# A change to a kernel

A Trainium2 kernel in raw Bass. Each change is traced through the code before it is run; then its result is given, and at the end why.

## The inputs

From the reference program:

~~~python
kernel_name = 'mk_conv_preact_d2_conv_nchw512_r4_e65bf3'
~~~

The reference program's inputs, by name, type and shape:

~~~text
x: float32 [32, 128, 56, 56]
L0_conv_w_offset: float32 [3, 1, 3]
L0_conv_w_deform: float32 [1, 1, 3]
L0_conv_b_deform: float32 [1]
L1_conv_k1_w: float32 [64, 128]
L1_conv_k1_b: float32 [64]
L1_conv_k1_g: float32 [64]
L1_conv_k1_be: float32 [64]
L1_conv_k1_m: float32 [64]
L1_conv_k1_v: float32 [64]
L1_conv_k2_w: float32 [64, 64]
L1_conv_k2_b: float32 [64]
L1_conv_k2_g: float32 [64]
L1_conv_k2_be: float32 [64]
L1_conv_k2_m: float32 [64]
L1_conv_k2_v: float32 [64]
L1_conv_q1_w: float32 [64, 128]
L1_conv_q1_b: float32 [64]
L1_conv_q1_g: float32 [64]
L1_conv_q1_be: float32 [64]
L1_conv_q1_m: float32 [64]
L1_conv_q1_v: float32 [64]
L1_conv_q2_w: float32 [64, 64]
L1_conv_q2_b: float32 [64]
L1_conv_q2_g: float32 [64]
L1_conv_q2_be: float32 [64]
L1_conv_q2_m: float32 [64]
L1_conv_q2_v: float32 [64]
L1_conv_v_w: float32 [64, 128]
L1_conv_v_b: float32 [64]
L1_conv_w_w: float32 [128, 64]
L1_conv_w_b: float32 [128]
~~~

## The kernel

This version passes the check below. Parts that the changes do not touch are left out, as marked.

~~~python
from contextlib import ExitStack
import concourse.bass as bass
from concourse import mybir
F32 = mybir.dt.float32
F32R = mybir.dt.float32r
I32 = mybir.dt.int32
ALU = mybir.AluOpType
ACT = mybir.ActivationFunctionType
P = 128
NIMG = 32
ROUND = 4
ROUNDS = (NIMG - 4) // ROUND
H = W = 56
HALO = 4
HD = 64
GN = 4
EPS = 1e-5
NEG = -1e30
LN3 = 1.0986122886681098
TAPS = 3
UNITS = 7
STRIPS = 7
SIDE = 8
UPIX = SIDE * SIDE
SPIX = UNITS * UPIX
CHUNKS = 8
BLOCKS = 8
PROWS = H + 2 * HALO
BPIX = PROWS * SIDE
PAIRS = 4
KEYS = 4 * UPIX
TILES = 25
BATCH = 448
RAWPIX = PROWS * W
RAWS = 4
RING = 5
EPAIRS = (TILES + 1) // 2
ESTRIPS = 4
BTYPES = 5
SCALE, TRANSPOSE, CONTEXT, FINAL = 1, 3, 5, 6
G_SLOT = [-11, -6, -4, 1, 3, 7, 10]
V_SLOT = [-8, -7, -4, -1, 3, 6, 10, 13]
CH = dict(stats=5, aggr=10, c1=11, d1=12, c2=14, d3=15, p3=15, c3=19, d4=20, a4=21, p4=21, d6=24,
          a6=24, d7=25, p7=25, c4=26, d9=27, p9=28, c5=29, d11=30, p11=30, pw=32, c6=33, d13=34,
          pb=36)
CHAIN_READS = ((2, "d1"), (4, "d3"), (7, "d4"), (11, "d9"), (13, "d11"), (16, "d13"))
STATS_PER_SLOT = 2
N_DG, N_PG, N_CG, N_AG = 16, 33 + 4 + 9, 6, 4
def half_tile(h):
    return divmod(h, UNITS)
def last_tile(s):
    return (UNITS * s + UNITS - 1) // 2
# ... lines 53 to 55 left out
    def __init__(self, offset, register=None):
        self.offset, self.register = offset, register
    def __add__(self, n):
        return Image(self.offset + n, self.register)
    def exists(self):
        return self.register is not None or 0 <= self.offset < NIMG
    def parity(self):
        return self.offset % 2
    def index(self):
        return self.offset if self.register is None else self.register * ROUND + self.offset
class Event:
    def __init__(self, sem, per, step=1):
        self.sem, self.per, self.step = sem, per, step
        self.before, self.here = 0, 0
    def next(self, n=1):
        self.here += n
        return self.sem
    def count(self, m, k):
        return max(0, m.offset // self.step * self.per + k - self.before)
    def end_part(self, rounds):
        self.before += self.here * rounds
        self.here = 0
def lagged(n, t, lag):
    return (n, t - lag) if t >= lag else (n + -1, t - lag + TILES)
def slots(first, last, drain=0, register=None):
# ... lines 81 to 85 left out
def build(nc, x, par, w1, w2, wv, wo, bo, bv, wg, out):
    with ExitStack() as ctx:
        def sb(name, shape, dt=F32):
            return ctx.enter_context(nc.sbuf_tensor(name, shape, dt))
        def sem(name):
            return ctx.enter_context(nc.semaphore(name))
        ident = sb("ident", [P, P])
        ones = sb("ones", [P, P])
        group_avg = sb("group_avg", [P, P])
        band = sb("band", [P, TAPS, P])
        conv = sb("conv", [P, TAPS, P])
        iota_i = sb("iota_i", [P, P], I32)
        iota_f = sb("iota_f", [P, P])
        base_i = sb("base_i", [P, TAPS], I32)
        base_f = sb("base_f", [P, TAPS])
        mhalf = sb("mhalf", [P, 2])
        mask = sb("mask", [P, 2, 2, SIDE, SIDE])
        edge = sb("edge", [P, 2, 2, SIDE, SIDE])
        inside = sb("inside", [P, 3, 3])
        edge_in = sb("edge_in", [P, 2, 2])
        par_s = sb("par_s", [P, 2, 5])
        bn_s = sb("bn_s", [P, 2])
        bn_t = sb("bn_t", [P, 2])
        bn_w = sb("bn_w", [P, 4, 2])
        w1_s = sb("w1_s", [P, P])
        w2_s = sb("w2_s", [P, P])
        wv_s = sb("wv_s", [P, P])
        wo_s = sb("wo_s", [P, P])
        bo_s = sb("bo_s", [P, 1])
        bv_s = sb("bv_s", [P, 1])
        wg_s = sb("wg_s", [P, 13])
        nbd = sb("nbd", [P, 1])
        w1T = sb("w1T", [P, P])
        w2T = sb("w2T", [P, P])
        woT = sb("woT", [P, P])
        wvoT = sb("wvoT", [P, P])
        bv_row = sb("bv_row", [P, P])
        wobv = sb("wobv", [P, P])
        raw = sb("raw", [P, RAWS, RAWPIX])
        xb = sb("xb", [P, PAIRS, CHUNKS, 2, UPIX])
# ... lines 126 to 135 left out
        qq = sb("qq", [P, TILES, P])
        kk = sb("kk", [P, BLOCKS, BPIX])
# ... lines 138 to 141 left out
        zs = sb("zs", [P, RING])
        rz = sb("rz", [P, RING])
        eT = sb("eT", [P, ESTRIPS * UNITS * 2 * UPIX])
        stats = sb("stats", [P, UNITS, 6])
# ... lines 146 to 149 left out
        diag = sb("diag", [P, P])
        pooled_row = sb("pooled_row", [P, P])
        junk = sb("junk", [P, P])
        ps_s = [ctx.enter_context(nc.psum_tensor(f"ps_s{i}", [P, 512], F32)) for i in range(2)]
        ps_t = [ctx.enter_context(nc.psum_tensor(f"ps_t{i}", [P, 512], F32)) for i in range(2)]
        ps_o = [ctx.enter_context(nc.psum_tensor(f"ps_o{i}", [P, 512], F32)) for i in range(2)]
        ps_p = ctx.enter_context(nc.psum_tensor("ps_p", [P, 512], F32))
        ps_v = ctx.enter_context(nc.psum_tensor("ps_v", [P, 512], F32))
# ... lines 158 to 160 left out
        in_par, in_w = sem("in_par"), sem("in_w")
        g_const = sem("g_const")
        g_bn = sem("g_bn")
        g_mask = sem("g_mask")
        v_zero = sem("v_zero")
        v_w = sem("v_w")
        t_w = sem("t_w")
        t_vo = sem("t_vo")
        v_tab = sem("v_tab")
        v_edge = sem("v_edge")
        copied = sem("copied")
        N_ID = 2
        N_BAND = N_ID + 1 + 3 + 4
        with nc.Block() as block:
            @block.sync
            def _(sp):
                sp.dma_start(par_s[:], par.rearrange("p (a b) -> p a b", a=2)).then_inc(in_par, 16)
                sp.dma_start(wg_s[:], wg.partition_broadcast(P)).then_inc(in_par, 16)
                sp.wait_ge(v_zero, 1)
                for s, d in ((w1_s[:], w1), (w2_s[0:HD, 0:HD], w2[0:HD, :]), (w2_s[HD:P, HD:P], w2[HD:P, :]), (wv_s[:], wv), (wo_s[:], wo), (bo_s[:], bo), (bv_s[:], bv)):
                    sp.dma_start(s, d).then_inc(in_w, 16)
                sp.wait_ge(g_mask, 1)
                sp.dma_start(mask[HD:P].rearrange("p a b c d -> p (a b c d)"),
                             mask[0:HD].rearrange("p a b c d -> p (a b c d)")).then_inc(copied, 16)
                sp.wait_ge(copied, 16)
            @block.gpsimd
            def _(gp):
                n = [0]
                def done(instruction):
                    n[0] += 1
                    instruction.then_inc(g_const, 1)
                    gp.wait_ge(g_const, n[0])
                done(gp.memset(ident[:], 0.0))
                done(gp.affine_select(out=ident[:], in_=ident[:], compare_op=ALU.not_equal, fill=1.0,
                                      base=0, pattern=[[-1, P]], channel_multiplier=1))
                done(gp.memset(ones[:], 1.0))
                g3 = group_avg[:].rearrange("p (a b) -> p a b", b=GN)
                done(gp.memset(group_avg[:], 1.0 / GN))
                done(gp.affine_select(out=g3, in_=g3, compare_op=ALU.is_ge, fill=0.0, base=0,
                                      pattern=[[-GN, P // GN], [0, GN]], channel_multiplier=1))
                done(gp.affine_select(out=g3, in_=g3, compare_op=ALU.is_ge, fill=0.0, base=GN - 1,
                                      pattern=[[GN, P // GN], [0, GN]], channel_multiplier=-1))
                done(gp.memset(band[:], 0.0))
                for j in range(TAPS):
                    done(gp.affine_select(out=band[:, j, :], in_=band[:, j, :], compare_op=ALU.not_equal,
                                          fill=1.0, base=1 - j, pattern=[[-1, P]], channel_multiplier=1))
                assert n[0] == N_BAND
                gp.wait_ge(in_par, 32)
                k = [0]
                def bn(instruction):
                    k[0] += 1
                    instruction.then_inc(g_bn, 1)
                    gp.wait_ge(g_bn, k[0])
                bn(gp.memset(mhalf[:], -0.5))
                bn(gp.tensor_scalar(bn_w[:, 0, :], par_s[:, :, 4], EPS, None, ALU.add))
                bn(gp.tensor_tensor(bn_w[:, 1, :], bn_w[:, 0, :], mhalf[:], ALU.pow))
                bn(gp.tensor_tensor(bn_w[:, 2, :], bn_w[:, 1, :], bn_w[:, 1, :], ALU.mult))
                bn(gp.tensor_tensor(bn_w[:, 2, :], bn_w[:, 2, :], bn_w[:, 0, :], ALU.mult))
                bn(gp.tensor_scalar(bn_w[:, 2, :], bn_w[:, 2, :], -0.5, 1.5, ALU.mult, ALU.add))
                bn(gp.tensor_tensor(bn_w[:, 1, :], bn_w[:, 1, :], bn_w[:, 2, :], ALU.mult))
                bn(gp.tensor_tensor(bn_s[:], bn_w[:, 1, :], par_s[:, :, 1], ALU.mult))
                bn(gp.tensor_tensor(bn_w[:, 3, :], par_s[:, :, 0], par_s[:, :, 3], ALU.subtract))
                bn(gp.tensor_tensor(bn_w[:, 3, :], bn_w[:, 3, :], bn_s[:], ALU.mult))
                bn(gp.tensor_tensor(bn_t[:], bn_w[:, 3, :], par_s[:, :, 2], ALU.add))
                bn(gp.tensor_scalar(nbd[:], wg_s[:, 12:13], -1.0, None, ALU.mult))
                done(gp.iota(iota_i[:], pattern=[[1, P]], base=0, channel_multiplier=0))
                done(gp.tensor_copy(iota_f[:], iota_i[:]))
                done(gp.iota(base_i[:], pattern=[[1, TAPS]], base=-1, channel_multiplier=1))
                done(gp.tensor_copy(base_f[:], base_i[:]))
                done(gp.memset(mask[:], NEG))
                taps = {(i * d, j * d) for d in (1, 2, 4) for i in (-1, 0, 1) for j in (-1, 0, 1)}
                for dr, dc in sorted(taps):
                    for half in range(2):
                        first = max(0, HALO + dc - SIDE * half)
                        last = min(SIDE, HALO + dc + SIDE - SIDE * half)
                        if first >= last:
                            continue
                        for i in range(2):
                            m = mask[0:HD, i, half, :, first:last]
                            done(gp.affine_select(out=m, in_=m, compare_op=ALU.not_equal,
                                                  fill=LN3 if dr == dc == 0 else 0.0,
                                                  base=SIDE * (HALO + dr - SIDE * i) - (SIDE * half + first - HALO - dc),
                                                  pattern=[[-SIDE, SIDE], [-1, last - first]],
                                                  channel_multiplier=1))
                gp.memset(zs[:], 1.0).then_inc(g_mask, 1)
            @block.vector
            def _(dve):
                nc.vector.memset(w2_s[:], 0.0).then_inc(v_zero, 1)
                nc.vector.memset(raw[:], 0.0)
                nc.vector.memset(xb[:], 0.0)
                nc.vector.memset(kk[:], 0.0)
                nc.vector.memset(qq[:], 0.0)
                nc.vector.memset(edge[:, 0], 0.0)
                nc.vector.memset(edge[:, 1], 1.0)
                nc.vector.memset(inside[:], 1.0).then_inc(v_edge, 1)
                dve.wait_ge(g_const, N_ID)
                dve.wait_ge(v_edge, 1)
                flat = junk[:].rearrange("p (h r c) -> p h r c", h=2, r=SIDE)
                eye = ident[:].rearrange("p (h r c) -> p h r c", h=2, r=SIDE)
                n = 1
                for k, (hs, rs, cs) in enumerate(((slice(0, 1), slice(0, SIDE), slice(0, HALO)),
                                                  (slice(1, 2), slice(0, SIDE), slice(HALO, SIDE)),
                                                  (slice(0, 2), slice(0, HALO), slice(0, SIDE)),
                                                  (slice(0, 2), slice(HALO, SIDE), slice(0, SIDE)))):
                    nc.vector.memset(junk[:], 1.0).then_inc(v_edge, 1)
                    dve.wait_ge(v_edge, n + 1)
                    nc.vector.memset(flat[:, hs, rs, cs], 0.0).then_inc(v_edge, 1)
                    dve.wait_ge(v_edge, n + 2)
                    nc.vector.scalar_tensor_tensor(diag[:], junk[:], 1.0, ident[:], ALU.mult, ALU.mult,
                                                   accum_out=edge_in[:, k // 2, k % 2:k % 2 + 1]).then_inc(v_edge, 1)
                    dve.wait_ge(v_edge, n + 3)
                    n += 3
                for r in range(3):
                    for c in range(3):
                        row = edge_in[:, 1, r // 2:r // 2 + 1]
                        column = edge_in[:, 0, c // 2:c // 2 + 1]
                        if r != 1 and c != 1:
                            nc.vector.tensor_tensor(inside[:, c, r:r + 1], row, column, ALU.mult).then_inc(v_edge, 1)
                            n += 1
                        elif r != 1 or c != 1:
                            nc.vector.tensor_copy(inside[:, c, r:r + 1], row if r != 1 else column).then_inc(v_edge, 1)
                            n += 1
                dve.wait_ge(v_edge, n)
                dve.wait_ge(g_bn, 12)
                dve.wait_ge(in_w, 7 * 16)
                nc.vector.tensor_scalar(w1_s[:], w1_s[:], bn_s[:, 0:1], None, ALU.mult).then_inc(v_w, 1)
                nc.vector.tensor_scalar(w2_s[:], w2_s[:], bn_s[:, 1:2], None, ALU.mult).then_inc(v_w, 1)
                dve.wait_ge(g_const, N_BAND)
                nc.vector.tensor_scalar(bv_row[:], ones[:], bv_s[:, 0:1], None, ALU.mult).then_inc(v_w, 1)
                for k in range(TAPS):
                    nc.vector.tensor_scalar(conv[:, k, :], band[:, 0, :], wg_s[:, 3 * k:3 * k + 1], None,
                                            ALU.mult).then_inc(v_w, 1)
                for j in (1, 2):
                    dve.wait_ge(v_w, 3 + 3 * j)
                    for k in range(TAPS):
                        nc.vector.scalar_tensor_tensor(conv[:, k, :], band[:, j, :],
                                                       wg_s[:, 3 * k + j:3 * k + j + 1], conv[:, k, :],
                                                       ALU.mult, ALU.add).then_inc(v_w, 1)
                dve.wait_ge(t_w, 1)
                nc.vector.tensor_copy(w1T[:], ps_p[:, 0:P]).then_inc(v_tab, 1)
                nc.vector.tensor_copy(w2T[:], ps_p[:, P:2 * P]).then_inc(v_tab, 1)
                nc.vector.tensor_copy(woT[:], ps_p[:, 2 * P:3 * P]).then_inc(v_tab, 1)
                dve.wait_ge(t_vo, 1)
                nc.vector.tensor_copy(wvoT[:], ps_v[:, 0:P]).then_inc(v_tab, 1)
                nc.vector.tensor_copy(wobv[:], ps_v[:, P:2 * P]).then_inc(v_tab, 1)
                dve.wait_ge(v_tab, 5)
            @block.tensor
            def _(pe):
                pe.wait_ge(g_const, N_ID)
                pe.wait_ge(v_w, 3)
                nc.tensor.transpose(ps_p[:, 0:P], w1_s[:], ident[:])
                nc.tensor.transpose(ps_p[:, P:2 * P], w2_s[:], ident[:])
                nc.tensor.transpose(ps_p[:, 2 * P:3 * P], wo_s[:], ident[:]).then_inc(t_w, 1)
                pe.wait_ge(v_tab, 3)
                nc.tensor.matmul(ps_v[:, 0:P], wv_s[0:HD, :], woT[0:HD, :], start=True, stop=True)
                nc.tensor.matmul(ps_v[:, P:2 * P], bv_row[0:HD, :], woT[0:HD, :], start=True,
                                 stop=True).then_inc(t_vo, 1)
        events = []
# ... lines 319 to 321 left out
        x_in = [event("x_in0", 16, 2), event("x_in1", 16, 2)]
# ... lines 323 to 342 left out
        bs_done = event("bs_done", UNITS)
        dg, pg, cg, ag = event("dg", N_DG), event("pg", N_PG), event("cg", N_CG), event("ag", N_AG)
        K_COPIES = [1, 1, 3, 1, 3, 1, 3]
# ... lines 346 to 351 left out
        def chain_at(n, t):
            for m, rel in ((n + 2, t), (n + 1, t + TILES)):
# ... lines 354 to 357 left out
        X_A, X_B, Y_A, Y_B = 24, 28, 32, 36
        def col(c, n=1):
            return g1[:, c:c + n]
        def images(first, last, drain=0, register=None):
            with nc.Block() as block:
                @block.sync
                def _(sp):
                    def load(m):
                        sp.wait_ge(stored[m.parity()].sem, stored[m.parity()].count(m + -4, 16))
                        sp.wait_ge(x_in[m.parity()].sem, x_in[m.parity()].count(m + -2, 16))
                        sp.dma_start(raw[:, m.offset % RAWS, HALO * W:(HALO + H) * W],
                                     x[m.index(), :, :]).then_inc(x_in[m.parity()].next(16), 16)
# ... lines 370 to 392 left out
                    def slot(n, t):
                        if t == 0 and (n + 2).exists():
                            load(n + 2)
                        m, k = lagged(n, t, FINAL)
# ... lines 397 to 410 left out
                def _(pe):
# ... lines 412 to 490 left out
                    def chain(m, at):
# ... lines 492 to 498 left out
                        def avg(k, src, ready, to):
                            pe.wait_ge(dg.sem, dg.count(m, ready))
                            nc.tensor.matmul(ps_v[:, to:to + 1], group_avg[:], src, start=True,
                                             stop=True).then_inc(cg.next(), 1)
                        if at == CH["c1"]:
                            avg(1, st[:, 0:1], 1, 0)
# ... lines 505 to 516 left out
                        if at == CH["c6"]:
# ... lines 518 to 520 left out
                            nc.tensor.matmul(ps_v[:, 2 * P:3 * P], ones[:], xb_diag[:], start=True,
                                             stop=True).then_inc(cg.next(), 1)
                    def slot(n, t):
                        if n.exists():
# ... lines 525 to 544 left out
                def _(act):
                    def exponentials(n, t):
# ... lines 547 to 605 left out
                def _(gp):
                    def chain(m, at):
                        def steps(first, *instructions):
                            for i, make in enumerate(instructions):
                                gp.wait_ge(pg.sem, pg.count(m, first + i))
# ... lines 611 to 691 left out
                    def slot(n, t):
                        for m, at in chain_at(n, t):
                            chain(m, at)
                        for m, rel in items_at(n, t):
                            for b in range(BLOCKS):
                                if rel == V_SLOT[b // 2 * 2] - 4 + b % 2:
                                    spread(m, b)
# ... lines 699 to 701 left out
                def _(dve):
                    def masked(n, t):
# ... lines 704 to 727 left out
                    def keys(m, g):
                        dve.wait_ge(qk_ps.sem, qk_ps.count(m, g + 1))
# ... lines 730 to 747 left out
                    def chain(m, at):
                        def step(k, instruction):
                            instruction.then_inc(dg.next(), 1)
                            dve.wait_ge(dg.sem, dg.count(m, k))
                        i = (at - CH["stats"]) * STATS_PER_SLOT
                        if i == 0:
                            dve.wait_ge(x_in[m.parity()].sem, x_in[m.parity()].count(m, 16))
                            dve.wait_ge(dg.sem, dg.count(m + -1, 1))
                        if 0 <= i < UNITS:
                            for u in range(i, min(i + STATS_PER_SLOT, UNITS)):
                                first = HALO * W + BATCH * u
                                nc.vector.bn_stats(stats[:, u, :], raw[:, m.offset % RAWS, first:first + BATCH]
                                                   ).then_inc(bs_done.next(), 1)
# ... lines 761 to 802 left out
                    def slot(n, t):
                        m, k = lagged(n, t, SCALE)
# ... lines 805 to 825 left out
        def restart(rounds=1):
            for ev in events:
                ev.end_part(rounds)
            with nc.Block() as block:
                @block.gpsimd
                def _(gp):
                    gp.sem_clear(range(events[0].sem.num, events[-1].sem.num + 1))
        images(-2, 1)
        restart()
        with nc.Fori(0, ROUNDS) as i:
            images(2, 1 + ROUND, register=i)
            restart(ROUNDS)
        images(NIMG - 2, NIMG - 1, drain=FINAL + 1)
def kernel(**inputs):
# ... lines 840 to 861 left out
    args = [nc.dram_tensor(k, t.shape, _mybir.dt.from_np(t.dtype), kind="ExternalInput").ap()
            for k, t in arrays.items()]
    args.append(nc.dram_tensor("out_0_dram", (NIMG, P, H * W), _mybir.dt.float32, kind="ExternalOutput").ap())
# ... lines 865 to 868 left out
~~~

## The check

Each version is built for the chip and then run in the instruction-level simulator with its race detector on. The run must end, and the outputs must be finite and agree with the reference within bounds. A version can fail by a data race, a semaphore race, a deadlock, NaN or inf, wrong values, a read of memory that it has not written, or a refusal by the build. The simulator fills memory that was never written with NaN and refuses most reads of bytes that still belong to an earlier tile.

## Change 1, to the kernel above

~~~diff
--- before.py
+++ after.py
@@ -40,11 +40,12 @@
 SCALE, TRANSPOSE, CONTEXT, FINAL = 1, 3, 5, 6
 G_SLOT = [-11, -6, -4, 1, 3, 7, 10]
 V_SLOT = [-8, -7, -4, -1, 3, 6, 10, 13]
-CH = dict(stats=5, aggr=10, c1=11, d1=12, c2=14, d3=15, p3=15, c3=19, d4=20, a4=21, p4=21, d6=24,
+STATS = {-11: (0, 1), 0: (2, 3), 7: (4, 5), 8: (6,)}
+LOAD = 10
+CH = dict(aggr=10, c1=11, d1=12, c2=14, d3=15, p3=15, c3=19, d4=20, a4=21, p4=21, d6=24,
           a6=24, d7=25, p7=25, c4=26, d9=27, p9=28, c5=29, d11=30, p11=30, pw=32, c6=33, d13=34,
           pb=36)
 CHAIN_READS = ((2, "d1"), (4, "d3"), (7, "d4"), (11, "d9"), (13, "d11"), (16, "d13"))
-STATS_PER_SLOT = 2
 N_DG, N_PG, N_CG, N_AG = 16, 33 + 4 + 9, 6, 4
 def half_tile(h):
     return divmod(h, UNITS)
@@ -99,8 +100,14 @@
         base_i = sb("base_i", [P, TAPS], I32)
         base_f = sb("base_f", [P, TAPS])
         mhalf = sb("mhalf", [P, 2])
+        zero = sb("zero", [P, 1])
+        where = sb("where", [P, 4])
+        apart = sb("apart", [P, 2, 16])
+        square = sb("square", [P, 2, 16])
+        none = sb("none", [P, 2, 16])
+        within = sb("within", [P, 2, 16])
+        cells = sb("cells", [P, 4, KEYS])
         mask = sb("mask", [P, 2, 2, SIDE, SIDE])
-        edge = sb("edge", [P, 2, 2, SIDE, SIDE])
         inside = sb("inside", [P, 3, 3])
         edge_in = sb("edge_in", [P, 2, 2])
         par_s = sb("par_s", [P, 2, 5])
@@ -161,160 +168,18 @@
         in_par, in_w = sem("in_par"), sem("in_w")
         g_const = sem("g_const")
         g_bn = sem("g_bn")
-        g_mask = sem("g_mask")
+        g_zs = sem("g_zs")
+        v_mask = sem("v_mask")
+        a_zero = sem("a_zero")
         v_zero = sem("v_zero")
         v_w = sem("v_w")
         t_w = sem("t_w")
         t_vo = sem("t_vo")
         v_tab = sem("v_tab")
         v_edge = sem("v_edge")
-        copied = sem("copied")
         N_ID = 2
-        N_BAND = N_ID + 1 + 3 + 4
-        with nc.Block() as block:
-            @block.sync
-            def _(sp):
-                sp.dma_start(par_s[:], par.rearrange("p (a b) -> p a b", a=2)).then_inc(in_par, 16)
-                sp.dma_start(wg_s[:], wg.partition_broadcast(P)).then_inc(in_par, 16)
-                sp.wait_ge(v_zero, 1)
-                for s, d in ((w1_s[:], w1), (w2_s[0:HD, 0:HD], w2[0:HD, :]), (w2_s[HD:P, HD:P], w2[HD:P, :]), (wv_s[:], wv), (wo_s[:], wo), (bo_s[:], bo), (bv_s[:], bv)):
-                    sp.dma_start(s, d).then_inc(in_w, 16)
-                sp.wait_ge(g_mask, 1)
-                sp.dma_start(mask[HD:P].rearrange("p a b c d -> p (a b c d)"),
-                             mask[0:HD].rearrange("p a b c d -> p (a b c d)")).then_inc(copied, 16)
-                sp.wait_ge(copied, 16)
-            @block.gpsimd
-            def _(gp):
-                n = [0]
-                def done(instruction):
-                    n[0] += 1
-                    instruction.then_inc(g_const, 1)
-                    gp.wait_ge(g_const, n[0])
-                done(gp.memset(ident[:], 0.0))
-                done(gp.affine_select(out=ident[:], in_=ident[:], compare_op=ALU.not_equal, fill=1.0,
-                                      base=0, pattern=[[-1, P]], channel_multiplier=1))
-                done(gp.memset(ones[:], 1.0))
-                g3 = group_avg[:].rearrange("p (a b) -> p a b", b=GN)
-                done(gp.memset(group_avg[:], 1.0 / GN))
-                done(gp.affine_select(out=g3, in_=g3, compare_op=ALU.is_ge, fill=0.0, base=0,
-                                      pattern=[[-GN, P // GN], [0, GN]], channel_multiplier=1))
-                done(gp.affine_select(out=g3, in_=g3, compare_op=ALU.is_ge, fill=0.0, base=GN - 1,
-                                      pattern=[[GN, P // GN], [0, GN]], channel_multiplier=-1))
-                done(gp.memset(band[:], 0.0))
-                for j in range(TAPS):
-                    done(gp.affine_select(out=band[:, j, :], in_=band[:, j, :], compare_op=ALU.not_equal,
-                                          fill=1.0, base=1 - j, pattern=[[-1, P]], channel_multiplier=1))
-                assert n[0] == N_BAND
-                gp.wait_ge(in_par, 32)
-                k = [0]
-                def bn(instruction):
-                    k[0] += 1
-                    instruction.then_inc(g_bn, 1)
-                    gp.wait_ge(g_bn, k[0])
-                bn(gp.memset(mhalf[:], -0.5))
-                bn(gp.tensor_scalar(bn_w[:, 0, :], par_s[:, :, 4], EPS, None, ALU.add))
-                bn(gp.tensor_tensor(bn_w[:, 1, :], bn_w[:, 0, :], mhalf[:], ALU.pow))
-                bn(gp.tensor_tensor(bn_w[:, 2, :], bn_w[:, 1, :], bn_w[:, 1, :], ALU.mult))
-                bn(gp.tensor_tensor(bn_w[:, 2, :], bn_w[:, 2, :], bn_w[:, 0, :], ALU.mult))
-                bn(gp.tensor_scalar(bn_w[:, 2, :], bn_w[:, 2, :], -0.5, 1.5, ALU.mult, ALU.add))
-                bn(gp.tensor_tensor(bn_w[:, 1, :], bn_w[:, 1, :], bn_w[:, 2, :], ALU.mult))
-                bn(gp.tensor_tensor(bn_s[:], bn_w[:, 1, :], par_s[:, :, 1], ALU.mult))
-                bn(gp.tensor_tensor(bn_w[:, 3, :], par_s[:, :, 0], par_s[:, :, 3], ALU.subtract))
-                bn(gp.tensor_tensor(bn_w[:, 3, :], bn_w[:, 3, :], bn_s[:], ALU.mult))
-                bn(gp.tensor_tensor(bn_t[:], bn_w[:, 3, :], par_s[:, :, 2], ALU.add))
-                bn(gp.tensor_scalar(nbd[:], wg_s[:, 12:13], -1.0, None, ALU.mult))
-                done(gp.iota(iota_i[:], pattern=[[1, P]], base=0, channel_multiplier=0))
-                done(gp.tensor_copy(iota_f[:], iota_i[:]))
-                done(gp.iota(base_i[:], pattern=[[1, TAPS]], base=-1, channel_multiplier=1))
-                done(gp.tensor_copy(base_f[:], base_i[:]))
-                done(gp.memset(mask[:], NEG))
-                taps = {(i * d, j * d) for d in (1, 2, 4) for i in (-1, 0, 1) for j in (-1, 0, 1)}
-                for dr, dc in sorted(taps):
-                    for half in range(2):
-                        first = max(0, HALO + dc - SIDE * half)
-                        last = min(SIDE, HALO + dc + SIDE - SIDE * half)
-                        if first >= last:
-                            continue
-                        for i in range(2):
-                            m = mask[0:HD, i, half, :, first:last]
-                            done(gp.affine_select(out=m, in_=m, compare_op=ALU.not_equal,
-                                                  fill=LN3 if dr == dc == 0 else 0.0,
-                                                  base=SIDE * (HALO + dr - SIDE * i) - (SIDE * half + first - HALO - dc),
-                                                  pattern=[[-SIDE, SIDE], [-1, last - first]],
-                                                  channel_multiplier=1))
-                gp.memset(zs[:], 1.0).then_inc(g_mask, 1)
-            @block.vector
-            def _(dve):
-                nc.vector.memset(w2_s[:], 0.0).then_inc(v_zero, 1)
-                nc.vector.memset(raw[:], 0.0)
-                nc.vector.memset(xb[:], 0.0)
-                nc.vector.memset(kk[:], 0.0)
-                nc.vector.memset(qq[:], 0.0)
-                nc.vector.memset(edge[:, 0], 0.0)
-                nc.vector.memset(edge[:, 1], 1.0)
-                nc.vector.memset(inside[:], 1.0).then_inc(v_edge, 1)
-                dve.wait_ge(g_const, N_ID)
-                dve.wait_ge(v_edge, 1)
-                flat = junk[:].rearrange("p (h r c) -> p h r c", h=2, r=SIDE)
-                eye = ident[:].rearrange("p (h r c) -> p h r c", h=2, r=SIDE)
-                n = 1
-                for k, (hs, rs, cs) in enumerate(((slice(0, 1), slice(0, SIDE), slice(0, HALO)),
-                                                  (slice(1, 2), slice(0, SIDE), slice(HALO, SIDE)),
-                                                  (slice(0, 2), slice(0, HALO), slice(0, SIDE)),
-                                                  (slice(0, 2), slice(HALO, SIDE), slice(0, SIDE)))):
-                    nc.vector.memset(junk[:], 1.0).then_inc(v_edge, 1)
-                    dve.wait_ge(v_edge, n + 1)
-                    nc.vector.memset(flat[:, hs, rs, cs], 0.0).then_inc(v_edge, 1)
-                    dve.wait_ge(v_edge, n + 2)
-                    nc.vector.scalar_tensor_tensor(diag[:], junk[:], 1.0, ident[:], ALU.mult, ALU.mult,
-                                                   accum_out=edge_in[:, k // 2, k % 2:k % 2 + 1]).then_inc(v_edge, 1)
-                    dve.wait_ge(v_edge, n + 3)
-                    n += 3
-                for r in range(3):
-                    for c in range(3):
-                        row = edge_in[:, 1, r // 2:r // 2 + 1]
-                        column = edge_in[:, 0, c // 2:c // 2 + 1]
-                        if r != 1 and c != 1:
-                            nc.vector.tensor_tensor(inside[:, c, r:r + 1], row, column, ALU.mult).then_inc(v_edge, 1)
-                            n += 1
-                        elif r != 1 or c != 1:
-                            nc.vector.tensor_copy(inside[:, c, r:r + 1], row if r != 1 else column).then_inc(v_edge, 1)
-                            n += 1
-                dve.wait_ge(v_edge, n)
-                dve.wait_ge(g_bn, 12)
-                dve.wait_ge(in_w, 7 * 16)
-                nc.vector.tensor_scalar(w1_s[:], w1_s[:], bn_s[:, 0:1], None, ALU.mult).then_inc(v_w, 1)
-                nc.vector.tensor_scalar(w2_s[:], w2_s[:], bn_s[:, 1:2], None, ALU.mult).then_inc(v_w, 1)
-                dve.wait_ge(g_const, N_BAND)
-                nc.vector.tensor_scalar(bv_row[:], ones[:], bv_s[:, 0:1], None, ALU.mult).then_inc(v_w, 1)
-                for k in range(TAPS):
-                    nc.vector.tensor_scalar(conv[:, k, :], band[:, 0, :], wg_s[:, 3 * k:3 * k + 1], None,
-                                            ALU.mult).then_inc(v_w, 1)
-                for j in (1, 2):
-                    dve.wait_ge(v_w, 3 + 3 * j)
-                    for k in range(TAPS):
-                        nc.vector.scalar_tensor_tensor(conv[:, k, :], band[:, j, :],
-                                                       wg_s[:, 3 * k + j:3 * k + j + 1], conv[:, k, :],
-                                                       ALU.mult, ALU.add).then_inc(v_w, 1)
-                dve.wait_ge(t_w, 1)
-                nc.vector.tensor_copy(w1T[:], ps_p[:, 0:P]).then_inc(v_tab, 1)
-                nc.vector.tensor_copy(w2T[:], ps_p[:, P:2 * P]).then_inc(v_tab, 1)
-                nc.vector.tensor_copy(woT[:], ps_p[:, 2 * P:3 * P]).then_inc(v_tab, 1)
-                dve.wait_ge(t_vo, 1)
-                nc.vector.tensor_copy(wvoT[:], ps_v[:, 0:P]).then_inc(v_tab, 1)
-                nc.vector.tensor_copy(wobv[:], ps_v[:, P:2 * P]).then_inc(v_tab, 1)
-                dve.wait_ge(v_tab, 5)
-            @block.tensor
-            def _(pe):
-                pe.wait_ge(g_const, N_ID)
-                pe.wait_ge(v_w, 3)
-                nc.tensor.transpose(ps_p[:, 0:P], w1_s[:], ident[:])
-                nc.tensor.transpose(ps_p[:, P:2 * P], w2_s[:], ident[:])
-                nc.tensor.transpose(ps_p[:, 2 * P:3 * P], wo_s[:], ident[:]).then_inc(t_w, 1)
-                pe.wait_ge(v_tab, 3)
-                nc.tensor.matmul(ps_v[:, 0:P], wv_s[0:HD, :], woT[0:HD, :], start=True, stop=True)
-                nc.tensor.matmul(ps_v[:, P:2 * P], bv_row[0:HD, :], woT[0:HD, :], start=True,
-                                 stop=True).then_inc(t_vo, 1)
+        N_IOTA = N_ID + 1 + 4
+        N_BAND = N_IOTA + 3 + 4
         events = []
         def event(name, per, step=1):
             events.append(Event(sem(name), per, step))
@@ -350,7 +215,7 @@
                 if m.exists():
                     yield m, rel
         def chain_at(n, t):
-            for m, rel in ((n + 2, t), (n + 1, t + TILES)):
+            for m, rel in ((n + 3, t - TILES), (n + 2, t), (n + 1, t + TILES)):
                 if m.exists():
                     yield m, rel
         D, SQ, VE, R, T0, PL, POS, ZS, EX, GATE, RG, M1, AV, D1, SQ1, VE1, R1, BM, M1G = (
@@ -362,6 +227,13 @@
             with nc.Block() as block:
                 @block.sync
                 def _(sp):
+                    sp.dma_start(par_s[:], par.rearrange("p (a b) -> p a b", a=2)).then_inc(in_par, 16)
+                    sp.dma_start(wg_s[:], wg.partition_broadcast(P)).then_inc(in_par, 16)
+                    def weights():
+                        sp.wait_ge(v_zero, 1)
+                        for s, d in ((w1_s[:], w1), (w2_s[0:HD, 0:HD], w2[0:HD, :]), (w2_s[HD:P, HD:P], w2[HD:P, :]),
+                                     (wv_s[:], wv), (wo_s[:], wo), (bo_s[:], bo), (bv_s[:], bv)):
+                            sp.dma_start(s, d).then_inc(in_w, 16)
                     def load(m):
                         sp.wait_ge(stored[m.parity()].sem, stored[m.parity()].count(m + -4, 16))
                         sp.wait_ge(x_in[m.parity()].sem, x_in[m.parity()].count(m + -2, 16))
@@ -391,8 +263,10 @@
                         sp.dma_start(v[0:HD, s, :, :], v[HD:P, s - 1, :, :]).then_inc(v_copied.next(16), 16)
                         sp.dma_start(v[HD:P, s, :, :], v[0:HD, s + 1, :, :]).then_inc(v_copied.next(16), 16)
                     def slot(n, t):
-                        if t == 0 and (n + 2).exists():
-                            load(n + 2)
+                        if t == LOAD and (n + 3).exists():
+                            load(n + 3)
+                            if n.offset == first:
+                                weights()
                         m, k = lagged(n, t, FINAL)
                         if k == TILES - 1 and m.exists():
                             store(m)
@@ -501,6 +375,7 @@
                             nc.tensor.matmul(ps_v[:, to:to + 1], group_avg[:], src, start=True,
                                              stop=True).then_inc(cg.next(), 1)
                         if at == CH["c1"]:
+                            pe.wait_ge(g_const, N_BAND)
                             avg(1, st[:, 0:1], 1, 0)
                         if at == CH["c2"]:
                             avg(2, col(SQ), 3, 1)
@@ -520,7 +395,25 @@
                             nc.tensor.matmul(ps_v[:, P:2 * P], yb_row[:], wvoT[:], start=True, stop=True)
                             nc.tensor.matmul(ps_v[:, 2 * P:3 * P], ones[:], xb_diag[:], start=True,
                                              stop=True).then_inc(cg.next(), 1)
+                    def tables(t):
+                        if t == CH["c2"] + 1:
+                            pe.wait_ge(g_const, N_ID)
+                            pe.wait_ge(v_w, 3)
+                            nc.tensor.transpose(ps_p[:, 0:P], w1_s[:], ident[:])
+                            nc.tensor.transpose(ps_p[:, P:2 * P], w2_s[:], ident[:])
+                            nc.tensor.transpose(ps_p[:, 2 * P:3 * P], wo_s[:], ident[:]).then_inc(t_w, 1)
+                        if t == CH["c3"] - 1:
+                            pe.wait_ge(v_tab, 3)
+                            pe.wait_ge(dg.sem, dg.count(Image(0), 4))
+                            nc.tensor.matmul(ps_v[:, 0:P], wv_s[0:HD, :], woT[0:HD, :], start=True, stop=True)
+                            nc.tensor.matmul(ps_v[:, P:2 * P], bv_row[0:HD, :], woT[0:HD, :], start=True,
+                                             stop=True).then_inc(t_vo, 1)
+                        if t == CH["c3"]:
+                            pe.wait_ge(v_w, 12)
+                            pe.wait_ge(v_tab, 5)
                     def slot(n, t):
+                        if n.offset == first + 1:
+                            tables(t)
                         if n.exists():
                             scores(n, t)
                         m, k = lagged(n, t, TRANSPOSE)
@@ -543,6 +436,13 @@
                         slot(n, t)
                 @block.scalar
                 def _(act):
+                    act.wait_ge(v_zero, 2)
+                    for to in (qq[:].rearrange("p a b -> p (a b)"), kk[:].rearrange("p a b -> p (a b)"),
+                               xb[:].rearrange("p a b c d -> p (a b c d)")):
+                        nc.scalar.activation(to, zero[:].to_broadcast([P, to.shape[1]]),
+                                             ACT.Copy).then_inc(a_zero, 1)
+                    act.wait_ge(g_zs, 1)
+                    act.wait_ge(a_zero, 1)
                     def exponentials(n, t):
                         i = t % RING
                         act.wait_ge(z_done.sem, z_done.count(n, t + 1))
@@ -604,6 +504,50 @@
                         slot(n, t)
                 @block.gpsimd
                 def _(gp):
+                    n = [0]
+                    def done(instruction):
+                        n[0] += 1
+                        instruction.then_inc(g_const, 1)
+                        gp.wait_ge(g_const, n[0])
+                    done(gp.memset(ident[:], 0.0))
+                    done(gp.affine_select(out=ident[:], in_=ident[:], compare_op=ALU.not_equal, fill=1.0,
+                                          base=0, pattern=[[-1, P]], channel_multiplier=1))
+                    done(gp.memset(ones[:], 1.0))
+                    done(gp.iota(iota_i[:], pattern=[[1, P]], base=0, channel_multiplier=0))
+                    done(gp.tensor_copy(iota_f[:], iota_i[:]))
+                    done(gp.iota(base_i[:], pattern=[[1, TAPS]], base=-1, channel_multiplier=1))
+                    done(gp.tensor_copy(base_f[:], base_i[:]))
+                    g3 = group_avg[:].rearrange("p (a b) -> p a b", b=GN)
+                    done(gp.memset(group_avg[:], 1.0 / GN))
+                    done(gp.affine_select(out=g3, in_=g3, compare_op=ALU.is_ge, fill=0.0, base=0,
+                                          pattern=[[-GN, P // GN], [0, GN]], channel_multiplier=1))
+                    done(gp.affine_select(out=g3, in_=g3, compare_op=ALU.is_ge, fill=0.0, base=GN - 1,
+                                          pattern=[[GN, P // GN], [0, GN]], channel_multiplier=-1))
+                    done(gp.memset(band[:], 0.0))
+                    for j in range(TAPS):
+                        done(gp.affine_select(out=band[:, j, :], in_=band[:, j, :], compare_op=ALU.not_equal,
+                                              fill=1.0, base=1 - j, pattern=[[-1, P]], channel_multiplier=1))
+                    assert n[0] == N_BAND
+                    gp.wait_ge(in_par, 32)
+                    k = [0]
+                    def bn(instruction):
+                        k[0] += 1
+                        instruction.then_inc(g_bn, 1)
+                        gp.wait_ge(g_bn, k[0])
+                    bn(gp.memset(mhalf[:], -0.5))
+                    bn(gp.tensor_scalar(bn_w[:, 0, :], par_s[:, :, 4], EPS, None, ALU.add))
+                    bn(gp.tensor_tensor(bn_w[:, 1, :], bn_w[:, 0, :], mhalf[:], ALU.pow))
+                    bn(gp.tensor_tensor(bn_w[:, 2, :], bn_w[:, 1, :], bn_w[:, 1, :], ALU.mult))
+                    bn(gp.tensor_tensor(bn_w[:, 2, :], bn_w[:, 2, :], bn_w[:, 0, :], ALU.mult))
+                    bn(gp.tensor_scalar(bn_w[:, 2, :], bn_w[:, 2, :], -0.5, 1.5, ALU.mult, ALU.add))
+                    bn(gp.tensor_tensor(bn_w[:, 1, :], bn_w[:, 1, :], bn_w[:, 2, :], ALU.mult))
+                    bn(gp.tensor_tensor(bn_s[:], bn_w[:, 1, :], par_s[:, :, 1], ALU.mult))
+                    bn(gp.tensor_tensor(bn_w[:, 3, :], par_s[:, :, 0], par_s[:, :, 3], ALU.subtract))
+                    bn(gp.tensor_tensor(bn_w[:, 3, :], bn_w[:, 3, :], bn_s[:], ALU.mult))
+                    bn(gp.tensor_tensor(bn_t[:], bn_w[:, 3, :], par_s[:, :, 2], ALU.add))
+                    bn(gp.tensor_scalar(nbd[:], wg_s[:, 12:13], -1.0, None, ALU.mult))
+                    gp.memset(zs[:], 1.0).then_inc(g_zs, 1)
+                    gp.wait_ge(a_zero, 3)
                     def chain(m, at):
                         def steps(first, *instructions):
                             for i, make in enumerate(instructions):
@@ -700,6 +644,110 @@
                         slot(n, t)
                 @block.vector
                 def _(dve):
+                    nc.vector.memset(w2_s[:], 0.0).then_inc(v_zero, 1)
+                    nc.vector.memset(zero[:], 0.0).then_inc(v_zero, 1)
+                    nc.vector.memset(raw[:, :, 0:HALO * W], 0.0)
+                    nc.vector.memset(raw[:, :, (HALO + H) * W:], 0.0).then_inc(v_zero, 1)
+                    nc.vector.memset(inside[:], 1.0).then_inc(v_edge, 1)
+                    dve.wait_ge(g_const, N_ID)
+                    dve.wait_ge(v_edge, 1)
+                    flat = junk[:].rearrange("p (h r c) -> p h r c", h=2, r=SIDE)
+                    eye = ident[:].rearrange("p (h r c) -> p h r c", h=2, r=SIDE)
+                    n = 1
+                    for k, (hs, rs, cs) in enumerate(((slice(0, 1), slice(0, SIDE), slice(0, HALO)),
+                                                      (slice(1, 2), slice(0, SIDE), slice(HALO, SIDE)),
+                                                      (slice(0, 2), slice(0, HALO), slice(0, SIDE)),
+                                                      (slice(0, 2), slice(HALO, SIDE), slice(0, SIDE)))):
+                        nc.vector.memset(junk[:], 1.0).then_inc(v_edge, 1)
+                        dve.wait_ge(v_edge, n + 1)
+                        nc.vector.memset(flat[:, hs, rs, cs], 0.0).then_inc(v_edge, 1)
+                        dve.wait_ge(v_edge, n + 2)
+                        nc.vector.scalar_tensor_tensor(diag[:], junk[:], 1.0, ident[:], ALU.mult, ALU.mult,
+                                                       accum_out=edge_in[:, k // 2, k % 2:k % 2 + 1]).then_inc(v_edge, 1)
+                        dve.wait_ge(v_edge, n + 3)
+                        n += 3
+                    for r in range(3):
+                        for c in range(3):
+                            row = edge_in[:, 1, r // 2:r // 2 + 1]
+                            column = edge_in[:, 0, c // 2:c // 2 + 1]
+                            if r != 1 and c != 1:
+                                nc.vector.tensor_tensor(inside[:, c, r:r + 1], row, column, ALU.mult).then_inc(v_edge, 1)
+                                n += 1
+                            elif r != 1 or c != 1:
+                                nc.vector.tensor_copy(inside[:, c, r:r + 1], row if r != 1 else column).then_inc(v_edge, 1)
+                                n += 1
+                    dve.wait_ge(v_edge, n)
+                    outer = [P, 2, SIDE, SIDE]
+                    steps = [0]
+                    def made(instruction):
+                        steps[0] += 1
+                        instruction.then_inc(v_mask, 1)
+                        dve.wait_ge(v_mask, steps[0])
+                    dve.wait_ge(g_const, N_IOTA)
+                    row, column, upper, eighth = (where[:, i:i + 1] for i in range(4))
+                    number = base_f[:, 1:2]
+                    made(nc.vector.scalar_tensor_tensor(square[:, 0, 1:16], iota_f[:, 1:16], float(SIDE),
+                                                        number.to_broadcast([P, 15]), ALU.mult, ALU.is_le,
+                                                        accum_out=eighth))
+                    made(nc.vector.tensor_scalar(upper, number, float(HD), None, ALU.is_ge))
+                    made(nc.vector.scalar_tensor_tensor(column, eighth, -float(SIDE), number, ALU.mult, ALU.add))
+                    made(nc.vector.scalar_tensor_tensor(row, upper, -float(SIDE), eighth, ALU.mult, ALU.add))
+                    nc.vector.tensor_scalar(apart[:, 0, :], iota_f[:, 0:16], row, float(HALO), ALU.subtract,
+                                            ALU.subtract).then_inc(v_mask, 1)
+                    steps[0] += 1
+                    made(nc.vector.tensor_scalar(apart[:, 1, :], iota_f[:, 0:16], column, float(HALO), ALU.subtract,
+                                                 ALU.subtract))
+                    made(nc.vector.tensor_tensor(square[:], apart[:], apart[:], ALU.mult))
+                    made(nc.vector.tensor_scalar(none[:], square[:], 0.0, None, ALU.is_equal))
+                    flat = [a[:].rearrange("p a b -> p (a b)") for a in (square, none, within)]
+                    made(nc.vector.scalar_tensor_tensor(flat[2], flat[0], 1.0, flat[1], ALU.is_equal, ALU.add))
+                    for d in (2, 4):
+                        made(nc.vector.scalar_tensor_tensor(flat[2], flat[0], float(d * d), flat[2],
+                                                            ALU.is_equal, ALU.add))
+                    def cross(k, a, op):
+                        for i in range(2):
+                            rows = a[:, 0, SIDE * i:SIDE * (i + 1)].unsqueeze(1).unsqueeze(3).to_broadcast(outer)
+                            columns = a[:, 1, :].rearrange("p (h c) -> p h c", h=2).unsqueeze(2).to_broadcast(outer)
+                            to = cells[:, k, P * i:P * (i + 1)].rearrange("p (h r c) -> p h r c", h=2, r=SIDE)
+                            nc.vector.tensor_tensor(to, rows, columns, op).then_inc(v_mask, 1)
+                            steps[0] += 1
+                    cross(0, within, ALU.mult)
+                    cross(1, square, ALU.is_equal)
+                    cross(2, none, ALU.max)
+                    cross(3, none, ALU.mult)
+                    dve.wait_ge(v_mask, steps[0])
+                    made(nc.vector.tensor_tensor(cells[:, 1, :], cells[:, 1, :], cells[:, 2, :], ALU.max))
+                    made(nc.vector.tensor_tensor(cells[:, 0, :], cells[:, 0, :], cells[:, 1, :], ALU.mult))
+                    made(nc.vector.tensor_scalar(cells[:, 0, :], cells[:, 0, :], -NEG, NEG, ALU.mult, ALU.add))
+                    made(nc.vector.scalar_tensor_tensor(mask[:].rearrange("p a b c d -> p (a b c d)"),
+                                                        cells[:, 3, :], LN3, cells[:, 0, :], ALU.mult, ALU.add))
+                    def tables(t):
+                        if t == CH["d1"] + 1:
+                            dve.wait_ge(g_bn, 12)
+                            dve.wait_ge(in_w, 7 * 16)
+                            nc.vector.tensor_scalar(w1_s[:], w1_s[:], bn_s[:, 0:1], None, ALU.mult).then_inc(v_w, 1)
+                            nc.vector.tensor_scalar(w2_s[:], w2_s[:], bn_s[:, 1:2], None, ALU.mult).then_inc(v_w, 1)
+                            nc.vector.tensor_scalar(bv_row[:], ones[:], bv_s[:, 0:1], None, ALU.mult).then_inc(v_w, 1)
+                        if t == CH["d3"] + 1:
+                            dve.wait_ge(g_const, N_BAND)
+                            for k in range(TAPS):
+                                nc.vector.tensor_scalar(conv[:, k, :], band[:, 0, :], wg_s[:, 3 * k:3 * k + 1], None,
+                                                        ALU.mult).then_inc(v_w, 1)
+                            for j in (1, 2):
+                                dve.wait_ge(v_w, 3 + 3 * j)
+                                for k in range(TAPS):
+                                    nc.vector.scalar_tensor_tensor(conv[:, k, :], band[:, j, :],
+                                                                   wg_s[:, 3 * k + j:3 * k + j + 1], conv[:, k, :],
+                                                                   ALU.mult, ALU.add).then_inc(v_w, 1)
+                            dve.wait_ge(t_w, 1)
+                            nc.vector.tensor_copy(w1T[:], ps_p[:, 0:P]).then_inc(v_tab, 1)
+                            nc.vector.tensor_copy(w2T[:], ps_p[:, P:2 * P]).then_inc(v_tab, 1)
+                            nc.vector.tensor_copy(woT[:], ps_p[:, 2 * P:3 * P]).then_inc(v_tab, 1)
+                        if t == CH["d3"] + 2:
+                            dve.wait_ge(t_vo, 1)
+                            nc.vector.tensor_copy(wvoT[:], ps_v[:, 0:P]).then_inc(v_tab, 1)
+                            nc.vector.tensor_copy(wobv[:], ps_v[:, P:2 * P]).then_inc(v_tab, 1)
+                            dve.wait_ge(v_tab, 5)
                     def masked(n, t):
                         i = t % RING
                         dve.wait_ge(s_done.sem, s_done.count(n, t + 1))
@@ -726,6 +774,7 @@
                             ps_o[(STRIPS * n.parity() + s) % 2][:, 0:SPIX].rearrange("p (r c) -> p r c", c=SIDE),
                             ALU.mult, ALU.add).then_inc(o_done.next(), 1)
                     def keys(m, g):
+                        dve.wait_ge(a_zero, 3)
                         dve.wait_ge(qk_ps.sem, qk_ps.count(m, g + 1))
                         dve.wait_ge(s_done.sem, s_done.count(m + -1, last_tile(min(g + 1, STRIPS - 1)) + 1))
                         a = kk[0:HD, g, HALO * SIDE + HALO:HALO * SIDE + HALO + 1]
@@ -749,15 +798,13 @@
                         def step(k, instruction):
                             instruction.then_inc(dg.next(), 1)
                             dve.wait_ge(dg.sem, dg.count(m, k))
-                        i = (at - CH["stats"]) * STATS_PER_SLOT
-                        if i == 0:
-                            dve.wait_ge(x_in[m.parity()].sem, x_in[m.parity()].count(m, 16))
-                            dve.wait_ge(dg.sem, dg.count(m + -1, 1))
-                        if 0 <= i < UNITS:
-                            for u in range(i, min(i + STATS_PER_SLOT, UNITS)):
-                                first = HALO * W + BATCH * u
-                                nc.vector.bn_stats(stats[:, u, :], raw[:, m.offset % RAWS, first:first + BATCH]
-                                                   ).then_inc(bs_done.next(), 1)
+                        for u in STATS.get(at, ()):
+                            if u == 0:
+                                dve.wait_ge(x_in[m.parity()].sem, x_in[m.parity()].count(m, 16))
+                                dve.wait_ge(dg.sem, dg.count(m + -1, 1))
+                            first = HALO * W + BATCH * u
+                            nc.vector.bn_stats(stats[:, u, :], raw[:, m.offset % RAWS, first:first + BATCH]
+                                               ).then_inc(bs_done.next(), 1)
                         if at == CH["aggr"]:
                             dve.wait_ge(bs_done.sem, bs_done.count(m, UNITS))
                             dve.wait_ge(dg.sem, dg.count(m, 0))
@@ -801,6 +848,8 @@
                             step(15, nc.vector.tensor_tensor(d_row[:], ps_v[:, P:2 * P], wobv[:], ALU.add))
                             step(16, nc.vector.tensor_copy(r_row[:], ps_v[:, 2 * P:3 * P]))
                     def slot(n, t):
+                        if n.offset == first + 1:
+                            tables(t)
                         m, k = lagged(n, t, SCALE)
                         if m.exists():
                             reciprocals(m, k)
@@ -823,19 +872,7 @@
                                 values(m, V_SLOT.index(rel))
                     for n, t in slots(first, last, drain, register):
                         slot(n, t)
-        def restart(rounds=1):
-            for ev in events:
-                ev.end_part(rounds)
-            with nc.Block() as block:
-                @block.gpsimd
-                def _(gp):
-                    gp.sem_clear(range(events[0].sem.num, events[-1].sem.num + 1))
-        images(-2, 1)
-        restart()
-        with nc.Fori(0, ROUNDS) as i:
-            images(2, 1 + ROUND, register=i)
-            restart(ROUNDS)
-        images(NIMG - 2, NIMG - 1, drain=FINAL + 1)
+        images(-3, NIMG - 1, drain=FINAL + 1)
 def kernel(**inputs):
     import numpy as _np
     import concourse.bacc as _bacc
~~~

### Trace

1. Hunks in order.
- Constants: `STATS = {-11: (0, 1), 0: (2, 3), 7: (4, 5), 8: (6,)}`, `LOAD = 10`; `stats` leaves `CH`.
- Buffers: `zero`, `where`, `apart`, `square`, `none`, `within`, `cells` are new, `edge` goes.
- Semaphores: `g_zs`, `v_mask`, `a_zero` are new; `g_mask`, `copied` go. The setup Block goes, and its work moves into `images`.
- `chain_at` also yields `(n + 3, t - TILES)`.
- sync: parameter DMAs, `weights()`, and `load(n + 3)` at t = 10.
- tensor: `tables` on `ps_p` and `ps_v`, and a wait on `N_BAND`.
- scalar: zeroes `qq`, `kk`, `xb`. gpsimd: constants. vector: edge, mask and `tables`.
- `restart` and `Fori` go, replaced by one `images(-3, NIMG - 1, drain=FINAL + 1)`.

2. Pipeline start. Slot n = -3, t = 10 loads image 0. At t = 14, `(n + 3, t - 25)` gives image 0 with at = -11, so units 0 and 1 are read after `x_in` reaches 16. Slot -2 does units 2,3 at t = 0, 4,5 at t = 7, 6 at t = 8, and `aggr` at t = 10. That is seven `bs_done` increments, matching `UNITS`. Image 1's units 0 and 1 come at slot -2, t = 14, behind image 0's `aggr`; `dve.wait_ge(dg.sem, dg.count(m + -1, 1))` asks for 1, already issued at t = 10. Negative `at` values match no `CH` entry, the least of which is 10.

3. Does the earlier load overwrite a live `raw` slot? `load(n + 3)` uses the slot of image n - 1. `lagged(n, 5, 6)` is (n - 1, 24), so the store is issued at t = 5 on the same queue, before the load at t = 10. `stored[...].count(m + -4, 16)` then demands its completion. For m = 0 to 3 the counts are at most 0. Middle trip m = 16 needs image 12 stored; last m = 31 is loaded at n = 28. No cycle shows, and the wait relative to m is the old one. The body of `store` is left out.

4. Setup on gpsimd. Count: ident 2, ones 3, four iota steps 7 = `N_IOTA`, group_avg 10, band 11, taps 14 = `N_BAND`; the assert holds. `done` waits after each instruction, which answers the Trainium skill's GPSIMD page, where consecutive Pool instructions do not order the cores. `bn` reaches 12. `g_zs` follows, then `a_zero` 3. Scalar raises `a_zero` before waiting on `g_zs`, so there is no cycle.

5. The zero fills. Scalar waits `v_zero` 2, which covers `zero`, then writes `qq`, `kk`, `xb` through Copy of a broadcast [P,1]: 3200, 4096 and 4096 elements, legal SBUF operands. `keys` on vector waits `a_zero` 3 before touching `kk`; gpsimd waits 3 before its slots; scalar itself waits 1, the `qq` fill. The writers of `qq` and `xb` are left out. Increments come from one engine in order.

6. `raw` is zeroed only in [0, 224) and [3360, 3584); the load fills [224, 3360). `bn_stats` spans 224 to 224 + 7·448 = 3360, so every read byte is written. Is the halo zero ordered for other engines, since nobody waits `v_zero` 3? Those memsets precede every `dg` increment on vector, and chain work on other engines for image 0 hangs on `dg`. The halo readers themselves are left out; the printed PE `avg` begins with `pe.wait_ge(dg.sem, ...)`.

7. Mask arithmetic. `base_f[:, 1]` = p. `eighth` sums 8i <= p for i = 1..15, which is floor(p/8), 15 at p = 127. The old `edge_in` use already relied on the accumulator summing. `column` = p % 8 and `row` = floor(p/8) - 8·upper, so partitions 64 to 127 repeat the lower half as the removed copy did. `apart` is key row minus query row minus 4, i.e. dr, and likewise dc. The old select fired where key row = qr + 4 + dr. `within` is 1 for squares 0, 1, 4, 16, each matching once. Allowed = within × within × max(equal squares, either zero), exactly the tap set for d = 1, 2, 4. Then 1e30 - 1e30 = 0, or -1e30; the centre adds LN3.

8. Mask shapes and order. `rows` becomes [P,2,8,8] by broadcasting half and column, `columns` by broadcasting row; `to` is a contiguous 128 block per i, giving (i, h, r, c) as `mask` has. Three free dimensions are within a 3-D pattern. Each dependent step waits through `made`; the eight `cross` increments are counted and awaited by `dve.wait_ge(v_mask, steps[0])`. The unwaited `apart[:, 0]` is covered by the next `made`.

9. Vector/tensor tables at n = -2.
- Vector t = 13 waits `g_bn` 12 and `in_w` 112 (7 DMAs issued at SP slot -3), then raises `v_w` to 3.
- Tensor t = 15 waits 3, transposes into `ps_p`, raises `t_w`.
- Vector t = 16 makes `conv` (`v_w` 6, 9, 12), waits `t_w`, copies to `v_tab` 3.
- Tensor t = 18 waits `v_tab` 3 and `dg` 4, writes `ps_v`, raises `t_vo`.
- Vector t = 17 waits `t_vo`, raises `v_tab` to 5.
- Tensor t = 19 waits `v_w` 12 and 5, then runs c3.

Can vector's t = 17 wait on a tensor t = 18 that needs later vector work? Tensor needs `dg` 4, made at d3 = 15, and `v_tab` 3, made at 16. Both are behind, so no cycle.

10. PSUM collisions. The PSUM page of the Trainium skill makes any two engines in one bank and quadrant at once an error. c1 writes column 0, d1 reads; c2 waits `dg` 3; d3 reads, recorded as (4, "d3"). The `ps_v` table write waits `dg` 4, so it follows that read. c3 follows `v_tab` 5, hence both copies out. `ps_p` is rewritten only after tensor has seen `v_tab` 3. Closed.

11. Removed barrier: other constants. Tensor waits `N_BAND` at c1, covering ident, ones, group_avg. Scalar waits `g_zs`, behind all gpsimd setup. `wg_s` reaches vector through `g_bn`, since gpsimd waited `in_par` 32. `wo_s`, `wv_s` reach tensor through vector's `in_w` then `v_w`. `bo_s` readers are left out; a wait for a `dg` step that vector makes after t = 13 carries `in_w`.

12. `diag` and `junk` are scratch in the edge code, finished under `v_edge` before any `dg`. `edge` has no printed reader.

13. Unrolled counts. With `before` at 0, image 31's `dg` ends at 512 and `pg` at 1472; `x_in` ends at 256 per parity. The semaphore ceiling is not something the Trainium skill states. With `register` None, `index()` is the plain offset and `exists()` bounds it to 0..31.

14. Python scoping: none of `n`, `k`, `steps`, `flat` is rebound before a closure that reads it has run. The `slot` functions read `first` from `images`; chain's own `first` is local. Space grows about 3.6 KiB per partition net; the total cannot be formed.

15. Weighing. No fault is found on printed lines. The riskiest new access is tensor's write of `ps_v[:, 0:P]` amid the chain, closed by `pe.wait_ge(dg.sem, dg.count(Image(0), 4))` before it and `pe.wait_ge(v_tab, 5)` after. Residual risk lies in unseen readers once covered by the block barrier, and in space. The forecast is a pass.

Verdict before the run: it passes the check (chance of passing: 81 in 100).

### Result

The version passed the check. It also gave the right result on a Trainium2 chip.

## Why change 1 passed

A near version failed with a data race:

~~~text
RaceCondition: Single-core race (core 0)
READ(raw) without proper synchronization with prior op WRITE(raw) that updates x_in0 to 16, but this READ only waited on x_in0 >= 0. The prior op is SDMA packets on HWDGE queue of SP (qSPDynamicHW) engines 0,1,2,3,4,5,6,7,8,9,10,11,12,13,14,15 (#2 on engine 0).
Prior Instruction I-56 :  SP DMACopy wait:S[x_in0]>=0 out=[dt.float32@raw_set+224:[[14336, 128], [1, 3136]]] in=[dt.float32@in_x_dram_set:[[3136, 128], [1, 3136]]] queue=qSPDynamicHW mode=Copy oob_is_err=True cce_op=AluOpType.bypass single_packet=False ant_dge_precooked=True  update:S[x_in0]+=16
[cut]
~~~

From that version to this one:

~~~diff
--- before.py
+++ after.py
@@ -264,9 +264,8 @@
                         sp.dma_start(v[HD:P, s, :, :], v[0:HD, s + 1, :, :]).then_inc(v_copied.next(16), 16)
                     def slot(n, t):
-                        if n.offset == first and t == 0:
-                            load(n + 2)
-                            weights()
                         if t == LOAD and (n + 3).exists():
                             load(n + 3)
+                            if n.offset == first:
+                                weights()
                         m, k = lagged(n, t, FINAL)
                         if k == TILES - 1 and m.exists():
@@ -414,5 +413,5 @@
                             pe.wait_ge(v_tab, 5)
                     def slot(n, t):
-                        if n.offset == first:
+                        if n.offset == first + 1:
                             tables(t)
                         if n.exists():
@@ -850,5 +849,5 @@
                             step(16, nc.vector.tensor_copy(r_row[:], ps_v[:, 2 * P:3 * P]))
                     def slot(n, t):
-                        if n.offset == first:
+                        if n.offset == first + 1:
                             tables(t)
                         m, k = lagged(n, t, SCALE)
@@ -874,5 +873,5 @@
                     for n, t in slots(first, last, drain, register):
                         slot(n, t)
-        images(-2, NIMG - 1, drain=FINAL + 1)
+        images(-3, NIMG - 1, drain=FINAL + 1)
 def kernel(**inputs):
     import numpy as _np
~~~

The easiest place to break is image 0's first read of `raw`. In `chain`, vector waits on `x_in` only under `if u == 0`. By `STATS`, unit 0 comes at `at` = -11, which `chain_at` reaches for image 0 only through `(n + 3, t - TILES)` at n = -3, t = 14. Units 2 and 3 (`at` 0), 4 and 5 (7) and 6 (8) carry no `x_in` wait and rely on that earlier one.

`images(-3, NIMG - 1, drain=FINAL + 1)` makes slot -3 exist, and `load(n + 3)` at `LOAD` = 10 issues image 0's DMA. At t = 14 vector waits for `x_in0` 16 and reads units 0 and 1; the later units follow that wait on the same engine.

The near version began at -2 and loaded image 0 with `load(n + 2)` at t = 0, so the `u == 0` branch never ran for image 0. The message names the write of `raw` at +224, length 3136, raising `x_in0` to 16, against a read that waited only for 0. The reader is cut; likely it is `bn_stats` of unit 2. Image 0 would also have had 5 `bs_done` increments against the `UNITS` = 7 awaited before `aggr` (not run). The rule comes from the code and the message.

The trace in hindsight. Step 2 decided it: it places image 0's load at slot -3, t = 10, its units 0 and 1 at t = 14 behind `x_in` 16, and counts seven `bs_done` increments. No step that bears on the result is false; the figure in step 14 is slightly off, since the printed shapes add 4628 bytes and drop 1024, a net 3604 bytes or about 3.5 KiB. The pass settles, for the simulator, the doubts over unseen readers and writers in steps 5, 6 and 11, the space total of step 14 and the unrolled semaphore counts of step 13; the chip run gave the right result as well. Step 3 rested on the left-out body of `store`, steps 5 and 11 on left-out writers and readers, and step 10 on left-out writers of `ps_p`.

To carry over. When a software pipeline's work moves to an earlier slot and one wait hangs on the first unit, check that the first slot of the unrolled range still issues that unit for the first image, since the later units borrow its wait.
